# A change to a kernel

A Trainium2 kernel in raw Bass. Each change is traced through the code before it is run; then its result is given, and at the end why.

## The inputs

From the reference program:

~~~python
kernel_name = 'mk_adaln_d2_jaxref_r8_0090d8'
~~~

The reference program's inputs, by name, type and shape:

~~~text
L0_attn_x: float32 [8, 512, 256]
L0_attn_Wq: float32 [16, 256, 16]
L0_attn_bq: float32 [16, 16]
L0_attn_Wk: float32 [4, 256, 16]
L0_attn_bk: float32 [4, 16]
L0_attn_Wv: float32 [4, 256, 16]
L0_attn_bv: float32 [4, 16]
L0_ffn_gate_w: float32 [64, 256]
L0_ffn_gate_bias: float32 [64]
L0_ffn_w_up_shared: float32 [256, 512]
L0_ffn_w_down_shared: float32 [512, 256]
L0_ffn_w1_experts: float32 [64, 256, 128]
L0_ffn_w2_experts: float32 [64, 128, 256]
L0_c: float32 [8, 256]
L0_wmod: float32 [256, 1536]
L1_attn_Wq: float32 [256, 256]
L1_attn_Wk: float32 [64, 256]
L1_attn_Wv: float32 [64, 256]
L1_attn_memory: float32 [64, 64]
L1_attn_memory_norm: float32 [64, 1]
L1_attn_memory_weight: float32 [1]
L1_ffn_router_w: float32 [32, 256]
L1_ffn_e_bias: float32 [32]
L1_ffn_W_gate: float32 [32, 256, 128]
L1_ffn_W_up: float32 [32, 256, 128]
L1_ffn_W_down: float32 [32, 128, 256]
L1_ffn_shared_gate: float32 [256, 256]
L1_ffn_shared_up: float32 [256, 256]
L1_ffn_shared_down: float32 [256, 256]
L1_c: float32 [8, 256]
L1_wmod: float32 [256, 1536]
~~~

## The kernel

This version passes the check below. Parts that the changes do not touch are left out, as marked.

~~~python
from contextlib import ExitStack
import numpy as np
import concourse.bass as bass
from concourse import mybir
F32 = mybir.dt.float32
BF16 = mybir.dt.bfloat16
I32 = mybir.dt.int32
ALU = mybir.AluOpType
ACT = mybir.ActivationFunctionType
AX = mybir.AxisListType
P = 128
B, S, C = 8, 512, 256
T = B * S
NT = T // P
QB = S // P
CC = C // P
NEG = -1.0e30
EPS = 1e-5
VW = 32
MROW = 96
KROWS = MROW + 3
NBUF = 4
PAIRS6 = [(0, 0), (0, 1), (1, 0), (1, 1), (0, 2), (2, 0)]
PAIRS9 = PAIRS6 + [(1, 2), (2, 1), (2, 2)]
ATT = [dict(g=4, d=16, pairs=PAIRS6, causal=True, scale=0.25),
# ... lines 26 to 30 left out
    def __init__(self, engine, sem, base=0):
        self.engine, self.sem, self.base, self.n = engine, sem, base, 0
# ... lines 33 to 36 left out
def setup(nc, mem, A):
    sb, d = mem.sb, mem.dram
    mem.ident = sb("ident", [P, P], F32)
    mem.identb = sb("identb", [P, P], BF16)
    mem.mask_q = sb("mask_q", [P, P], BF16)
    mem.mask_k = sb("mask_k", [P, P], BF16)
    mem.before = sb("before", [P, P], BF16)
    mem.onesb = sb("onesb", [P, P], BF16)
    mem.modT = sb("modT", [P, 2, 6 * CC, B], F32)
    mem.wq0 = sb("wq0", [P, CC, C], F32)
    mem.wk0 = sb("wk0", [P, CC, 64], F32)
    mem.wv0 = sb("wv0", [P, CC, 64], F32)
    mem.bq0 = sb("bq0", [P, CC], F32)
    mem.bk0 = sb("bk0", [64, 1], F32)
    mem.bv0 = sb("bv0", [P, 64], F32)
    mem.gbias = [sb("gbias0", [P, 64], F32), sb("gbias1", [P, 32], F32)]
    mem.wmem = sb("wmem", [P, 2], F32)
    mem.memr = sb("memr", [P, 2, 65], F32)
    turned = [("gwT", A["L0_ffn_gate_w"], 64), ("wqT", A["L1_attn_Wq"], 256), ("wkT", A["L1_attn_Wk"], 64),
# ... lines 56 to 59 left out
        mem.named[name] = sb(name, [P, CC, rows], F32)
    blocks = [(name, src, r, min(P, rows - r)) for name, src, rows in turned for r in range(0, rows, P)]
    NBK = len(blocks)
    mem.mod_d = d("mod_d", [2, B, 6 * C], F32)
# ... lines 64 to 207 left out
def prime(nc, sems):
    with nc.Block() as block:
        @block.gpsimd
        def _(pool):
            for sem in sems:
                nc.gpsimd.sem_inc(sem, 1)
def projections(nc, mem, l, x_src):
    a = ATT[l]
    G, D, R = a["g"], a["d"], len(a["pairs"])
# ... lines 217 to 221 left out
    with ExitStack() as c:
        def sb(n, s, t):
            return c.enter_context(nc.sbuf_tensor(f"{n}_a{l}", s, t))
        def sem(n):
            return mem.sem(f"a{l}_{n}")
# ... lines 227 to 247 left out
        x_in, var_ok, rstd_ok, xn_ok, turned, h_ok = (sem(n) for n in ("x_in", "var", "rstd", "xn", "turned", "h"))
        proj, q_full, part1, rest1, part2, part3 = (sem(n) for n in ("proj", "full", "p1", "r1", "p2", "p3"))
        v_ok, stored, own, low_ok, exp_ok, elu_ok, mem_ps, mem_ok, vset, st2 = (
            sem(n) for n in ("v", "stored", "own", "low", "exp", "elu", "memps", "mem", "vset", "pst"))
# ... lines 252 to 268 left out
        def _(v):
# ... lines 270 to 272 left out
            V.memset(vs[:, :, :, D:D + 1], 1.0).then_inc(vset, 1)
            v.wait_ge(vset, 2)
            with V.Fori(0, B) as b:
# ... lines 276 to 286 left out
                v.wait_ge(turned, b * CC + 1)
                for i in range(QB):
                    V.tensor_scalar(xn[:, i, :], x4[:, i, :], mv[:, i, 0:1], rstd[:, i:i + 1],
# ... lines 290 to 296 stand in the diff
                    n = P if m < 2 else GD
                    v.wait_ge(part1, b * 3 + m + 1)
                    V.tensor_tensor(rest[0:n, m, :], full[0:n, m, :], parts[0:n, m, 0, :], ALU.subtract).then_inc(rest1, 1)
                v.wait_ge(proj, b * 4 + 4 + 1)
                v.wait_ge(stored, b * 16 * NST + 1)
                o = vs[:, :, :, 0:D]
                i = ps_v[:, 0:QB * GD].rearrange("p (i g d) -> p i g d", g=G, d=D)
# ... lines 304 to 308 left out
                last.then_inc(v_ok, 1)
                for m in range(3):
                    n = P if m < 2 else GD
                    v.wait_ge(part2, b * 3 + m + 1)
                    V.tensor_tensor(parts[0:n, m, 2, :], rest[0:n, m, :], parts[0:n, m, 1, :], ALU.subtract).then_inc(part3, 1)
                if l == 1:
# ... lines 315 to 318 left out
                    V.tensor_scalar(elu[:, :, :], elu[:, :, :], -1.0, None, ALU.add).then_inc(elu_ok, 1)
                    for m in range(CC):
                        v.wait_ge(mem_ps, b * CC + m + 1)
                        for h in range(2):
# ... lines 323 to 329 stand in the diff
                                last = V.scalar_tensor_tensor(
                                    out=amem[:, i, qn * 64:(qn + 1) * 64], in0=ps_m[:, i // 2, i % 2, 65 * h:65 * h + 64],
                                    scalar=mem.wmem[:, 0:1], in1=rden[:, i, h:h + 1].to_broadcast([P, 64]),
                                    op0=ALU.mult, op1=ALU.mult)
                        last.then_inc(mem_ok, 1)
        @block.scalar
        def _(s):
            with nc.scalar.Fori(0, B) as b:
                s.wait_ge(stored, b * 16 * NST + 1)
                s.wait_ge(part3, b * 3 + 1)
# ... lines 340 to 352 stand in the diff
                    s.wait_ge(rest1, b * 3 + m + 1)
                    nc.scalar.activation(parts[0:n, m, 1, :], rest[0:n, m, :], ACT.Copy).then_inc(part2, 1)
                if l == 1:
                    s.wait_ge(low_ok, b + 1)
# ... lines 357 to 363 stand in the diff
                            n = 2 * m + half_m
                            dst = q_stack[bass.ds(b, 1), :, r * D:(r + 1) * D, :, :]
# ... lines 366 to 370 left out
                    s.dma_start(k_stack[bass.ds(b, 1), :, r * D:(r + 1) * D, :].rearrange("b g d s -> (b g) d s"),
                                parts[0:GD, 2, kp, :]).then_inc(stored, 16)
                s.dma_start(v_blocks[bass.ds(b, 1)].rearrange("b g p i w -> (b p) i g w"), vs[:, :, :, :]).then_inc(stored, 16)
                if l == 1:
                    s.wait_ge(mem_ok, b * 4 + 4 + 1)
# ... lines 376 to 378 left out
        def _(t):
            with nc.tensor.Fori(0, B) as b:
                t.wait_ge(xn_ok, b * QB + QB + 1)
                t.wait_ge(h_ok, b * CC + 1)
                for cc in range(CC):
                    for i in range(QB):
                        last = nc.tensor.transpose(ps_t[:, cc, i * P:(i + 1) * P], xn[:, i, cc * P:(cc + 1) * P], mem.ident[:, :])
                    last.then_inc(turned, 1)
                t.wait_ge(h_ok, b * CC + CC + 1)
                t.wait_ge(q_full, b * 3 + 1)
                t.wait_ge(v_ok, b + 1)
                for m in range(3):
# ... lines 391 to 394 left out
                    last.then_inc(proj, 1)
                for i in range(QB):
                    for cc in range(CC):
                        last = nc.tensor.matmul(ps_v[:, i * GD:(i + 1) * GD], hT[:, cc, i * P:(i + 1) * P], wv[:, cc, :],
# ... lines 399 to 405 stand in the diff
                            last = nc.tensor.matmul(ps_m[:, i // 2, i % 2, 0:130], elu[:, m, i * P:(i + 1) * P],
                                                    mem.memr[:, :, :].rearrange("p a n -> p (a n)"), start=True, stop=True)
                        last.then_inc(mem_ps, 1)
def attention(nc, mem, l):
    a = ATT[l]
    G, D, R, causal, scale = a["g"], a["d"], len(a["pairs"]), a["causal"], a["scale"]
    RD, U, NI = R * D, B * G, B * G // NBUF
# ... lines 413 to 416 left out
    with ExitStack() as c:
        def sb(n, s, t):
            return c.enter_context(nc.sbuf_tensor(f"{n}_b{l}", s, t))
        def sem(n):
            return mem.sem(f"b{l}_{n}")
        qs = [sb(f"qs{k}", [P, 4, S], BF16) for k in range(NBUF)]
        ks = [sb(f"ks{k}", [P, S], BF16) for k in range(NBUF)]
        vb = [sb(f"vb{k}", [P, QB, VW], F32) for k in range(NBUF)]
        pt = sb("pt", [P, 2, 4, S], F32)
        negmax = sb("negmax", [P, 2, 4, QB], F32)
        mparts = sb("mparts", [16, 3, P], BF16)
        mrest = sb("mrest", [16, P], F32)
        oT = sb("oT", [P, S], F32)
# ... lines 430 to 443 stand in the diff
            for k in range(NBUF):
                slot(k, 0, k, True, False)
            with engine.Fori(1, NI - 1) as it:
                for k in range(NBUF):
                    slot(it * NBUF + k, it, k, False, False)
            for k in range(NBUF):
                slot(U - NBUF + k, NI - 1, k, False, True)
        def ahead(it, k, n):
            return (k + n) % NBUF, it + (k + n) // NBUF
# ... lines 453 to 455 left out
        def _(sp):
            def load(u, k):
                sp.dma_start(qs[k][0:RD, :, :].rearrange("r j s -> r (j s)"), q_stack[bass.ds(u, 1)].rearrange("u r n -> (u r) n")).then_inc(ld[k], 16)
                sp.dma_start(ks[k][0:RD, :], k_stack[bass.ds(u, 1)].rearrange("u r n -> (u r) n")).then_inc(ld[k], 16)
                sp.dma_start(vb[k][:, :, :].rearrange("p i w -> p (i w)"), v_blocks[bass.ds(u, 1)].rearrange("u r n -> (u r) n")).then_inc(ld[k], 16)
            def max_rows(k):
                for p in range(3):
                    sp.dma_start(qs[k][MROW + p:MROW + p + 1, :, :].rearrange("a j (i q) -> a (j i) q", q=P),
                                 mparts[:, p, :]).then_inc(mrow[k], 16)
            def store(u, k):
                sp.dma_start(out_d[bass.ds(u, 1)].rearrange("u p n -> (u p) n"),
                             o_out[:, k % 2].rearrange("p i j d -> p (i j d)")).then_inc(o_stored[k % 2], 16)
# ... lines 468 to 488 stand in the diff
        @block.gpsimd
        def _(pool):
            for k in range(NBUF):
                nc.gpsimd.memset(qs[k][:, :, :], 0.0).then_inc(cleared, 1)
                nc.gpsimd.memset(ks[k][:, :], 0.0).then_inc(cleared, 1)
            pool.wait_ge(cleared, 2 * NBUF)
            for k in range(NBUF):
# ... lines 496 to 501 stand in the diff
                    lo, hi = cols(s)
                    if not (first and k == 0 and s < 2):
                        sc.wait_ge(pv_done, g - 1)
                    for pair in range(2):
# ... lines 506 to 587 stand in the diff
                for j in range(4):
# ... lines 589 to 629 stand in the diff
            slots(nc.tensor, slot)
            turn_out(U - 1)
def after_attention(nc, mem, l, x_src):
    G, D = ATT[l]["g"], ATT[l]["d"]
    E = MOE[l]["e"]
    HC = 4 if l == 0 else 2
    router = mem.named["gwT"] if l == 0 else mem.named["rwT"]
    with ExitStack() as c:
        def sb(n, s, t):
            return c.enter_context(nc.sbuf_tensor(f"{n}_c{l}", s, t))
        def sem(n):
            return mem.sem(f"c{l}_{n}")
# ... lines 642 to 646 left out
        t4 = sb("t4", [P, QB, C], F32)
# ... lines 648 to 668 left out
        (x_in, rows_in, w_in, own, x1_ok, var_ok, rstd_ok, xn_ok, turned, h_ok, hrow_ok, logit, ex_ok, score_ok,
         hid_ps, act_ok, hid_ok, down_ps, base_ok, h_st, base_st, init) = (
            sem(n) for n in ("x", "rows", "w", "own", "x1", "var", "rstd", "xn", "turned", "h", "hrow", "logit",
# ... lines 672 to 677 left out
        def _(sp):
# ... lines 679 to 681 left out
            with nc.sync.Fori(0, B) as b:
                sp.wait_ge(x1_ok, b + 1)
# ... lines 684 to 689 left out
                sp.wait_ge(base_ok, b + 1)
# ... lines 691 to 693 left out
        def _(pool):
            g = nc.gpsimd
            g.memset(half[:, :], -0.5).then_inc(init, 1)
            pool.wait_ge(init, 1)
            with g.Fori(0, B) as b:
# ... lines 699 to 703 left out
                g.tensor_tensor(hrows[:, :, :], xn[:, :, :], rows[:, 1, :].unsqueeze(1).to_broadcast([P, QB, C]), ALU.mult).then_inc(hrow_ok, 1)
                pool.wait_ge(hrow_ok, b * 2 + 1 + 1)
                g.tensor_tensor(hrows[:, :, :], hrows[:, :, :], rows[:, 0, :].unsqueeze(1).to_broadcast([P, QB, C]), ALU.add).then_inc(hrow_ok, 1)
        @block.vector
        def _(v):
            V = nc.vector
            with V.Fori(0, B) as b:
                do = Chain(v, own, b * K_OWN)
                v.wait_ge(base_ok, b + 1)
                v.wait_ge(x_in, (b + 1) * 16 * NL)
                if l == 0:
                    for i in range(QB):
                        last = V.tensor_tensor(t4[:, i, :].rearrange("p (g n) -> p g n", g=G), att[:, :, i, :],
                                               gate[:, :].rearrange("p (g n) -> p g n", g=G), ALU.mult)
                    do(last)
                else:
                    do(V.tensor_scalar(att[:, :, :, :], att[:, :, :, :], mem.wmem[:, 1:2], None, ALU.mult))
                    for i in range(QB):
                        last = V.tensor_tensor(t4[:, i, :].rearrange("p (j g d) -> p j g d", j=4, g=G),
                                               att[:, :, i, :].rearrange("p g (j d) -> p j g d", j=4),
                                               amem[:, i, :].rearrange("p (j g d) -> p j g d", j=4, g=G), ALU.add)
# ... lines 725 to 731 stand in the diff
                V.memset(mark[:, :], 0.0)
# ... lines 733 to 738 left out
                for i in range(QB):
                    V.tensor_scalar(xn[:, i, :], x1[:, i, :], mv[:, i, 0:1], rstd[:, i:i + 1],
                                    ALU.subtract, ALU.mult).then_inc(xn_ok, 1)
                for cc in range(CC):
# ... lines 743 to 749 stand in the diff
                    for h in range(HC):
# ... lines 751 to 757 stand in the diff
                    V.tensor_tensor(hid[:, :, :], hid[:, :, :], ps_u[:, 2:4, :], ALU.mult).then_inc(hid_ok, 1)
# ... lines 759 to 761 left out
                do(V.tensor_tensor(t4[:, :, :], ps_t[:, :, :].rearrange("p a (i c) -> p (a i) c", c=C),
                                   rows[:, 2, :].unsqueeze(1).to_broadcast([P, QB, C]), ALU.mult))
                V.tensor_tensor(base[:, :, :], t4[:, :, :], x1[:, :, :], ALU.add).then_inc(base_ok, 1)
                assert do.n == K_OWN
        @block.scalar
        def _(s):
            A = nc.scalar.activation
            with nc.scalar.Fori(0, B) as b:
                s.wait_ge(logit, b + 1)
                s.wait_ge(score_ok, b + 1)
                A(ex[:, :, :], ps_l[:, 0:QB * E].rearrange("p (i e) -> p i e", e=E), ACT.Exp, scale=-1.0).then_inc(ex_ok, 1)
                if l == 0:
                    s.wait_ge(hid_ok, b * HC + 1)
                    for h in range(HC):
                        s.wait_ge(hid_ps, b * HC + h + 1)
                        A(sig[:, h, :], ps_u[:, h, :], ACT.Relu).then_inc(act_ok, 1)
                else:
                    s.wait_ge(hid_ok, b + 1)
                    s.wait_ge(hid_ps, b * HC + HC)
# ... lines 781 to 787 stand in the diff
        @block.tensor
        def _(t):
            mm = nc.tensor.matmul
            if l == 0:
                t.wait_ge(w_in, 32)
            with nc.tensor.Fori(0, B) as b:
                t.wait_ge(base_ok, b + 1)
                t.wait_ge(xn_ok, b * QB + QB)
                for cc in range(CC):
                    for i in range(QB):
                        last = nc.tensor.transpose(ps_t[:, cc, i * P:(i + 1) * P], xn[:, i, cc * P:(cc + 1) * P], mem.ident[:, :])
                    last.then_inc(turned, 1)
                t.wait_ge(h_ok, b * CC + CC)
                t.wait_ge(ex_ok, b + 1)
# ... lines 802 to 805 left out
                t.wait_ge(act_ok, (b * HC if l == 0 else b) + 1)
# ... lines 807 to 818 left out
def routing(nc, mem, l):
    m = MOE[l]
    E, N, K, GS = m["e"], m["n"], m["k"], m["e"] // m["n"]
    with ExitStack() as c:
        def sb(n, s, t=F32):
            return c.enter_context(nc.sbuf_tensor(f"{n}_d{l}", s, t))
        def sem(n):
            return mem.sem(f"d{l}_{n}")
        biased = sb("biased", [P, NT, E])
        hi = [sb(f"hi{k}", [P, NT * N, GS // 2]) for k in range(2)]
        lo = [sb(f"lo{k}", [P, NT * N, GS // 2]) for k in range(2)]
# ... lines 830 to 853 left out
        own, init, picked, counted, listed, eid_ok, eid_st = (sem(n) for n in ("own", "init", "picked", "counted", "listed", "eid", "eidst"))
# ... lines 855 to 858 left out
        def _(pool):
            g = nc.gpsimd
            g.memset(lower[:, :, :], 1.0).then_inc(init, 1)
            pool.wait_ge(init, 1)
            g.affine_select(out=lower[:, :, :], in_=lower[:, :, :], compare_op=ALU.is_gt, fill=0.0, base=0,
                            pattern=[[1, N], [-1, N]], channel_multiplier=0).then_inc(init, 1)
            g.iota(tix[:, :], pattern=[[P, 2]], base=0, channel_multiplier=1, allow_small_or_imprecise_dtypes=True).then_inc(init, 1)
            g.iota(ebase[:, 0, :], pattern=[[m["cap"] or 0, E]], base=0, channel_multiplier=0, allow_small_or_imprecise_dtypes=True).then_inc(init, 1)
# ... lines 867 to 889 left out
        def _(v):
# ... lines 891 to 893 left out
            sc = mem.scores[:, :, 0:E]
# ... lines 895 to 1004 left out
def experts_any(nc, mem):
    TL, E = MOE[0]["tiles"], MOE[0]["e"]
    assert TL % 4 == 0
    with ExitStack() as c:
        def sb(n, s, t=F32):
            return c.enter_context(nc.sbuf_tensor(f"{n}_e0", s, t))
        def sem(n):
            return mem.sem(f"e0_{n}")
# ... lines 1013 to 1020 left out
        ps_x = c.enter_context(nc.psum_tensor("ps_x_e0", [P, 2, 512], F32))
        ps_h = c.enter_context(nc.psum_tensor("ps_h_e0", [P, 2, 512], F32))
        ps_r = c.enter_context(nc.psum_tensor("ps_r_e0", [P, 2, 512], F32))
        ps_y = c.enter_context(nc.psum_tensor("ps_y_e0", [P, 2, 512], F32))
        x_in = [sem(f"x{k}") for k in range(4)]
# ... lines 1026 to 1032 stand in the diff
        w1_d = mem.A["L0_ffn_w1_experts"].rearrange("e (c p) i -> p e c i", p=P)
        w2_d = mem.A["L0_ffn_w2_experts"].rearrange("e i c -> i e c")
        def slots(engine, slot):
            for k in range(4):
                slot(k, 0, k)
            with engine.Fori(1, TL // 4) as it:
                for k in range(4):
                    slot(it * 4 + k, it, k)
# ... lines 1041 to 1045 left out
        def _(sp):
# ... lines 1047 to 1055 left out
            def slot(s, it, k):
                if stage(s, 0) and (not isinstance(s, int) or s + 3 < TL):
                    if not (isinstance(s, int) and s < 1):
# ... lines 1059 to 1065 stand in the diff
            with nc.sync.Fori(1, TL // 4 - 1) as it:
                for k in range(4):
                    slot(it * 4 + k, it, k)
            for k in range(7):
                slot(TL - 4 + k, TL // 4 - 1 + k // 4, k % 4)
            for k in range(4):
                sp.wait_ge(y_st[k], 16 * (TL // 4) + 1)
        @block.tensor
        def _(t):
            mm = nc.tensor.matmul
            t.wait_ge(t_in, 16)
            t.wait_ge(w_in, 16 * 3 * (E // 8))
            def slot(s, it, k):
                if stage(s, 3):
                    n = s - 3
# ... lines 1081 to 1087 stand in the diff
                    q = (k - 2) % 2
                    t.wait_ge(r_ok, s - 1)
                    nc.tensor.transpose(ps_r[:, q, 0:P], r[:, q, :], mem.ident[:, :]).then_inc(r_turned, 1)
                if stage(s, 1):
                    e = nc.tensor.value_load(table[0:1, bass.ds(s - 1, 1)], min_val=0, max_val=E - 1)
                    q = (k - 1) % 2
                    t.wait_ge(xT_ok, s)
                    for cc in range(CC):
                        last = mm(ps_h[:, q, 0:P], xT[:, q, cc * P:(cc + 1) * P], w1[:, bass.ds(e, 1), cc, :].rearrange("p e c -> p (e c)"),
                                  start=(cc == 0), stop=(cc == CC - 1))
                    last.then_inc(h_ps, 1)
                if stage(s, 0):
                    t.wait_ge(x_in[k], it * 16 + 16)
                    for cc in range(CC):
                        last = nc.tensor.transpose(ps_x[:, k % 2, cc * P:(cc + 1) * P], xin[:, k, cc * P:(cc + 1) * P], mem.ident[:, :])
                    last.then_inc(x_turned, 1)
            slots(nc.tensor, slot)
        @block.vector
        def _(v):
            V = nc.vector
            def slot(s, it, k):
                if stage(s, 3):
                    v.wait_ge(y_ps, s - 2)
                    if not (isinstance(s, int) and s - 3 < 4):
                        v.wait_ge(y_st[(k - 3) % 4], (it - (1 if k < 3 else 0)) * 16 + 1)
                    V.tensor_copy(y[:, (k - 3) % 4, :], ps_y[:, (k - 3) % 2, 0:C]).then_inc(y_ok, 1)
                if stage(s, 0):
                    v.wait_ge(x_turned, s + 1)
                    if not (isinstance(s, int) and s < 2):
                        v.wait_ge(h_ps, s - 1)
                    V.tensor_copy(xT[:, k % 2, :], ps_x[:, k % 2, 0:C]).then_inc(xT_ok, 1)
# ... lines 1119 to 1121 left out
            def slot(s, it, k):
                if stage(s, 2):
                    q = (k - 2) % 2
                    a.wait_ge(r_turned, s - 1)
                    if not (isinstance(s, int) and s - 2 < 2):
                        a.wait_ge(y_ps, s - 3)
                    nc.scalar.activation(aT[:, q, :], ps_r[:, q, 0:P], ACT.Square).then_inc(aT_ok, 1)
                if stage(s, 1):
                    q = (k - 1) % 2
                    a.wait_ge(h_ps, s)
                    if not (isinstance(s, int) and s - 1 < 2):
                        a.wait_ge(r_turned, s - 2)
                    nc.scalar.activation(r[:, q, :], ps_h[:, q, 0:P], ACT.Relu).then_inc(r_ok, 1)
            slots(nc.scalar, slot)
def experts_capped(nc, mem):
    E, CAP = MOE[1]["e"], MOE[1]["cap"]
    R2 = CAP - P
    with ExitStack() as c:
        def sb(n, s, t=F32):
            return c.enter_context(nc.sbuf_tensor(f"{n}_e1", s, t))
        def sem(n):
            return mem.sem(f"e1_{n}")
        NB = 4
# ... lines 1145 to 1157 left out
        y_st = [sem(f"yst{k}") for k in range(2)]
        own, x_turned, xT_ok, g_ps, sig_ok, a_ok, y_ps, y_ok = (sem(n) for n in ("own", "xturn", "xT", "g", "sig", "a", "yps", "y"))
# ... lines 1160 to 1162 left out
        A = mem.A
        def slots(engine, slot, lead=0):
# ... lines 1165 to 1183 left out
            def slot(s, it, k):
                if not isinstance(s, int) or s + 2 < E:
                    if not (isinstance(s, int) and s < 2):
                        sp.wait_ge(y_ps, s - 1)
                    load(s + 2, (k + 2) % 4)
            slots(nc.sync, slot)
        @block.tensor
        def _(t):
            mm = nc.tensor.matmul
            def slot(s, it, k):
                if stage(s, 2):
                    q, b = k % 2, (k - 2) % 4
                    t.wait_ge(a_ok, s - 1)
                    if not (isinstance(s, int) and s - 2 < 2):
                        t.wait_ge(y_ok, s - 3)
                    mm(ps_y[:, q, 0:C], aT[:, q, 0:P], wd[:, b, :], start=True, stop=True)
                    mm(ps_y[0:R2, q, C:2 * C], aT[:, q, P:CAP], wd[:, b, :], start=True, stop=True, skip_group_check=True).then_inc(y_ps, 1)
                if stage(s, 1):
                    q, b = (k - 1) % 2, (k - 1) % 4
                    t.wait_ge(xT_ok, s)
                    for n in range(2):
                        for cc in range(CC):
                            last = mm(ps_g[:, q, n * CAP:(n + 1) * CAP], wgu[:, b, n, cc, :], xT[:, q, cc, :], start=(cc == 0), stop=(cc == CC - 1))
                    last.then_inc(g_ps, 1)
                if stage(s, 0):
                    q = k % 2
                    t.wait_ge(ld[k], it * 80 + 80)
                    for cc in range(CC):
                        nc.tensor.transpose(ps_x[:, q, cc * CAP:cc * CAP + P], xa[:, k, cc * P:(cc + 1) * P], mem.ident[:, :])
                        last = nc.tensor.transpose(ps_x[:, q, cc * CAP + P:(cc + 1) * CAP], xb[0:R2, k, cc * P:(cc + 1) * P], mem.ident[0:R2, 0:R2])
                    last.then_inc(x_turned, 1)
# ... lines 1215 to 1218 left out
            def slot(s, it, k):
                if stage(s, 0):
                    v.wait_ge(x_turned, s + 1)
                    if not (isinstance(s, int) and s < 2):
                        v.wait_ge(g_ps, s - 1)
                    V.tensor_copy(xT[:, k % 2, :, :], ps_x[:, k % 2, 0:CC * CAP].rearrange("p (c n) -> p c n", n=CAP)).then_inc(xT_ok, 1)
                if stage(s, 1):
                    q = (k - 1) % 2
                    n = s - 1
                    v.wait_ge(sig_ok, s)
                    do = Chain(v, own, n * 3)
                    do(V.tensor_scalar(sig[:, :], sig[:, :], 1.0, None, ALU.add))
                    do(V.reciprocal(sig[:, :], sig[:, :]))
                    do(V.tensor_tensor(gu[:, :], ps_g[:, q, 0:CAP], sig[:, :], ALU.mult))
                    if not (isinstance(s, int) and n < 2):
                        v.wait_ge(y_ps, s - 2)
                    V.tensor_tensor(aT[:, q, :], gu[:, :], ps_g[:, q, CAP:2 * CAP], ALU.mult).then_inc(a_ok, 1)
# ... lines 1236 to 1238 left out
            def slot(s, it, k):
                if stage(s, 2):
                    q = k % 2
                    a.wait_ge(y_ps, s - 1)
                    if not (isinstance(s, int) and s - 2 < 2):
                        a.wait_ge(y_st[q], (it * 2 + k // 2 - 1) * 32)
                    nc.scalar.activation(y[:, q, 0, :], ps_y[:, q, 0:C], ACT.Copy)
                    nc.scalar.activation(y[0:R2, q, 1, :], ps_y[0:R2, q, C:2 * C], ACT.Copy).then_inc(y_ok, 1)
                    a.wait_ge(y_ok, s - 1)
                    a.dma_start(ys[bass.ds(s - 2, 1), 0:P].rearrange("e r c -> (e r) c"), y[:, q, 0, :]).then_inc(y_st[q], 16)
                    a.dma_start(ys[bass.ds(s - 2, 1), P:CAP].rearrange("e r c -> (e r) c"), y[0:R2, q, 1, :]).then_inc(y_st[q], 16)
                if stage(s, 1):
                    q = (k - 1) % 2
                    a.wait_ge(g_ps, s)
                    if not (isinstance(s, int) and s - 1 < 1):
                        a.wait_ge(a_ok, s - 1)
                    nc.scalar.activation(sig[:, :], ps_g[:, q, 0:CAP], ACT.Exp, scale=-1.0).then_inc(sig_ok, 1)
# ... lines 1256 to 1258 left out
def combine(nc, mem, l, dst):
    K = MOE[l]["k"]
    with ExitStack() as c:
        def sb(n, s, t=F32):
            return c.enter_context(nc.sbuf_tensor(f"{n}_f{l}", s, t))
        def sem(n):
            return mem.sem(f"f{l}_{n}")
        NB = 4
# ... lines 1267 to 1273 left out
        st = [sem(f"st{k}") for k in range(NB)]
        own, done, gates = sem("own"), sem("done"), sem("gates")
# ... lines 1276 to 1318 left out
def clear_slots(nc, mem):
    with ExitStack() as c:
        zero = c.enter_context(nc.sbuf_tensor("zero", [P, 16 * C], F32))
        cleared = mem.sem("z_cleared")
# ... lines 1323 to 1335 left out
class Memory:
# ... lines 1337 to 1340 left out
    def sem(self, name):
        self.sems.append(self.nc.alloc_semaphore(name))
        return self.sems[-1]
# ... lines 1344 to 1351 left out
        mem = Memory(nc, ctx)
        mem.A = A
        mem.q_stack = [mem.dram(f"q_stack{l}", [B, a["g"], len(a["pairs"]) * a["d"], 4, S], BF16) for l, a in enumerate(ATT)]
        mem.k_stack = [mem.dram(f"k_stack{l}", [B, a["g"], len(a["pairs"]) * a["d"], S], BF16) for l, a in enumerate(ATT)]
        mem.v_blocks = [mem.dram(f"v_blocks{l}", [B, a["g"], P, QB, VW], F32) for l, a in enumerate(ATT)]
        mem.att_d = [mem.dram(f"att_d{l}", [B, a["g"], P, QB * 4 * a["d"]], F32) for l, a in enumerate(ATT)]
        mem.amem_d = mem.dram("amem_d", [B, S, C], F32)
        mem.h_d = mem.dram("h_d", [B, S, C], F32)
        mem.base_d = mem.dram("base_d", [B, S, C], F32)
        mem.x2_d = mem.dram("x2_d", [B, S, C], F32)
        mem.xs_d = mem.dram("xs_d", [SLOTS[0] + 1, C], F32)
        mem.ys_d = mem.dram("ys_d", [SLOTS[0] + 1, C], F32)
        mem.eid_d = mem.dram("eid_d", [MOE[0]["tiles"]], I32)
        mem.scores = mem.sb("scores", [P, NT, 64], F32)
        mem.wk = mem.sb("wk", [P, NT, 8], F32)
        mem.gidx = mem.sb("gidx", [P, NT, 8], I32)
        mem.zeroed = ctx.enter_context(nc.semaphore("zeroed"))
        mem.zero_count = 16 * (SLOTS[0] // (16 * P) + 2)
# ... lines 1370 to 1384 left out
def kernel(**inputs):
# ... lines 1386 to 1391 left out
    for name, value in inputs.items():
        a = _np.ascontiguousarray(value)
        arrays[f"in_{name}"] = a
        A[name] = nc.dram_tensor(f"in_{name}", a.shape, _mybir.dt.from_np(a.dtype), kind="ExternalInput").ap()
# ... lines 1396 to 1399 left out
~~~

## The check

Each version is built for the chip and then run in the instruction-level simulator with its race detector on. The run must end, and the outputs must be finite and agree with the reference within bounds. A version can fail by a data race, a semaphore race, a deadlock, NaN or inf, wrong values, a read of memory that it has not written, or a refusal by the build. The simulator fills memory that was never written with NaN and refuses most reads of bytes that still belong to an earlier tile.

## Change 1, to the kernel above

~~~diff
--- before.py
+++ after.py
@@ -290,7 +290,7 @@
                                     ALU.subtract, ALU.mult).then_inc(xn_ok, 1)
                 v.wait_ge(proj, b * 4 + 1)
                 for cc in range(CC):
-                    v.wait_ge(turned, b * CC + cc + 1 + 1)
+                    v.wait_ge(turned, b * CC + cc + 2)
                     V.tensor_scalar(hT[:, cc, :], ps_t[:, cc, :], mem.modT[:, l, 2 + cc, bass.ds(b, 1)],
                                     mem.modT[:, l, 0 + cc, bass.ds(b, 1)], ALU.mult, ALU.add).then_inc(h_ok, 1)
                 for m in range(3):
@@ -323,7 +323,7 @@
                             den = ps_m[:, :, :, :].rearrange("p a i n -> p (a i) n")[:, :, 65 * h + 64]
                             last = V.reciprocal(rden[:, :, h], den)
                         last.then_inc(mem_ok, 1)
-                        v.wait_ge(mem_ok, b * 4 + 2 * m + 1 + 1)
+                        v.wait_ge(mem_ok, b * 4 + 2 * m + 2)
                         for i in range(QB):
                             for h in range(2):
                                 qn = 2 * m + h
@@ -340,13 +340,13 @@
                 s.wait_ge(elu_ok, b * l + 1)
                 for m in range(3):
                     n = P if m < 2 else GD
-                    s.wait_ge(proj, b * 4 + m + 1 + 1)
+                    s.wait_ge(proj, b * 4 + m + 2)
                     bias = (mem.bq0[:, m:m + 1] if m < 2 else mem.bk0[:, :]) if l == 0 else 0.0
                     if l == 0:
                         nc.scalar.activation(full[0:n, m, :], ps_q[0:n, m, :], ACT.Identity, bias=bias).then_inc(q_full, 1)
                     else:
                         nc.scalar.activation(full[0:n, m, :], ps_q[0:n, m, :], ACT.Copy).then_inc(q_full, 1)
-                    s.wait_ge(q_full, b * 3 + m + 1 + 1)
+                    s.wait_ge(q_full, b * 3 + m + 2)
                     nc.scalar.activation(parts[0:n, m, 0, :], full[0:n, m, :], ACT.Copy).then_inc(part1, 1)
                 for m in range(3):
                     n = P if m < 2 else GD
@@ -357,7 +357,7 @@
                     nc.scalar.activation(low[:, :, :], low[:, :, :], ACT.Exp).then_inc(exp_ok, 1)
                 s.wait_ge(part2, b * 3 + 3)
                 s.wait_ge(part3, b * 3 + 3 + 1)
-                s.wait_ge(v_ok, b + 1 + 1)
+                s.wait_ge(v_ok, b + 2)
                 for r, (qp, kp) in enumerate(a["pairs"]):
                     for m in range(CC):
                         for half_m in range(2):
@@ -399,7 +399,7 @@
                                                 start=(cc == 0), stop=(cc == CC - 1))
                 last.then_inc(proj, 1)
                 if l == 1:
-                    t.wait_ge(elu_ok, b + 1 + 1)
+                    t.wait_ge(elu_ok, b + 2)
                     for m in range(CC):
                         t.wait_ge(mem_ok, b * 4 + 2 * m + 1)
                         for i in range(QB):
@@ -430,14 +430,18 @@
         rsum = sb("rsum", [P, QB, 4], F32)
         o_out = sb("o_out", [P, 2, QB, 4, D], F32)
         st = c.enter_context(nc.psum_tensor(f"st_b{l}", [P, 4, 512], F32))
-        mx = c.enter_context(nc.psum_tensor(f"mx_b{l}", [P, 2, 512], F32))
+        side = c.enter_context(nc.psum_tensor(f"side_b{l}", [P, 3, 512], F32))
         pv = c.enter_context(nc.psum_tensor(f"pv_b{l}", [P, 512], F32))
-        turn = c.enter_context(nc.psum_tensor(f"turn_b{l}", [P, 512], F32))
         ld = [sem(f"loaded{k}") for k in range(NBUF)]
         mrow = [sem(f"mrow{k}") for k in range(NBUF)]
-        mx_done, reduced, st_done, exp_done, pv_done = (sem(n) for n in ("mx", "red", "st", "exp", "pv"))
-        m_turned, m_ready, own, evac, o_turned, o_ready_pre, o_ready, init, cleared = (
-            sem(n) for n in ("mT", "mready", "own", "evac", "oT", "rsum", "oready", "init", "cleared"))
+        mx_done, items, st_done, exp_done, pv_done = (sem(n) for n in ("mx", "items", "st", "exp", "pv"))
+        m_turned, own, evac, o_turned, quotients, init, cleared = (
+            sem(n) for n in ("mT", "own", "evac", "oT", "rsum", "init", "cleared"))
+        ITEMS, TURN_MAX, TURN_OUT = 18, 4, 13
+        def item(u, pos):
+            return (u + 2) * ITEMS + pos
+        def score_pos(s, j):
+            return s * 4 + j + (1 if s > 0 else 0) + (1 if s > 2 else 0)
         o_stored = [sem(f"ostored{k}") for k in range(2)]
         block = c.enter_context(nc.Block())
         def slots(engine, slot):
@@ -468,21 +472,21 @@
             sp.wait_ge(init, NBUF)
             for k in range(NBUF):
                 load(k, k)
-            sp.wait_ge(m_ready, 1)
+            sp.wait_ge(items, item(-1, TURN_MAX) + 1)
             max_rows(0)
             def slot(u, it, k, first, last):
                 k1, _ = ahead(it, k, 1)
                 if not (last and k == NBUF - 1):
-                    sp.wait_ge(m_ready, u + 2)
+                    sp.wait_ge(items, item(u, TURN_MAX) + 1)
                     max_rows(k1)
                 if not (first and k == 0):
-                    sp.wait_ge(o_ready, u)
+                    sp.wait_ge(items, item(u, TURN_OUT) + 1)
                     store(u - 1, (k - 1) % NBUF)
                 if not last:
                     sp.wait_ge(pv_done, u * QB + QB)
                     load(u + NBUF, k)
             slots(nc.sync, slot)
-            sp.wait_ge(o_ready, U)
+            sp.wait_ge(items, item(U, TURN_OUT) + 1)
             store(U - 1, NBUF - 1)
             for k in range(2):
                 sp.wait_ge(o_stored[k], 8 * U)
@@ -496,6 +500,11 @@
                 nc.gpsimd.memset(ks[k][96:128, :], 1.0).then_inc(init, 1)
         @block.scalar
         def _(sc):
+            def evacuate(u, fresh):
+                sc.wait_ge(pv_done, u * QB + QB)
+                if not fresh:
+                    sc.wait_ge(o_turned, u)
+                nc.scalar.activation(oT[:, :], pv[:, :], ACT.Copy).then_inc(evac, 1)
             def slot(u, it, k, first, last):
                 for s in range(QB):
                     g = u * QB + s
@@ -506,82 +515,85 @@
                         sc.wait_ge(st_done, g * 2 + pair + 1)
                         nc.scalar.activation(pt[:, s % 2, 2 * pair:2 * pair + 2, lo:hi], st[:, 2 * pair:2 * pair + 2, lo:hi],
                                              ACT.Exp, scale=scale).then_inc(exp_done, 1)
+                    if s == 0 and not (first and k == 0):
+                        evacuate(u - 1, first and k == 1)
             slots(nc.scalar, slot)
+            evacuate(U - 1, False)
         @block.vector
         def _(v):
             V = nc.vector
-            def reduce_max(vu, k, s):
+            def reduce_max(vu, k, s, j):
                 w = (s + 1) * P if causal else S
-                for j in range(4):
-                    n = vu * 16 + s * 4 + j
-                    v.wait_ge(mx_done, n + 1)
-                    V.tensor_reduce(negmax[:, k % 2, j, s:s + 1], mx[:, j % 2, 0:w], axis=AX.X, op=ALU.max, negate=True).then_inc(reduced, 1)
-            def split_max(u, it, k, never_sent):
+                v.wait_ge(mx_done, vu * 16 + s * 4 + j + 1)
+                V.tensor_reduce(negmax[:, k % 2, j, s:s + 1], side[:, score_pos(s, j) % 3, 0:w],
+                                axis=AX.X, op=ALU.max, negate=True).then_inc(items, 1)
+            def split_max(u, it, k, fresh):
+                m = side[0:16, TURN_MAX % 3, 0:P]
                 v.wait_ge(m_turned, u + 1)
-                if not never_sent:
+                if not fresh:
                     kp, ip = (k - 1) % NBUF, it - (1 if k == 0 else 0)
                     v.wait_ge(mrow[kp], ip * 48 + 48)
                 do = Chain(v, own, u * 3)
-                do(V.tensor_copy(mparts[:, 0, :], turn[0:16, 0:P]))
-                do(V.tensor_tensor(mrest[:, :], turn[0:16, 0:P], mparts[:, 0, :], ALU.subtract))
+                do(V.tensor_copy(mparts[:, 0, :], m))
+                do(V.tensor_tensor(mrest[:, :], m, mparts[:, 0, :], ALU.subtract))
                 do(V.tensor_copy(mparts[:, 1, :], mrest[:, :]))
-                V.tensor_tensor(mparts[:, 2, :], mrest[:, :], mparts[:, 1, :], ALU.subtract).then_inc(m_ready, 1)
-            def evacuate(u):
-                v.wait_ge(pv_done, u * QB + QB)
-                V.tensor_copy(oT[:, :], pv[:, :]).then_inc(evac, 1)
+                V.tensor_tensor(mparts[:, 2, :], mrest[:, :], mparts[:, 1, :], ALU.subtract).then_inc(items, 1)
             def finish(u, it, k, early):
                 v.wait_ge(o_turned, u + 1)
                 if not early:
                     v.wait_ge(o_stored[k % 2], it * 32 + 16 * (k // 2))
-                t4 = turn[:, :].rearrange("p (i j w) -> p i j w", i=QB, w=VW)
-                V.reciprocal(rsum[:, :, :], t4[:, :, :, D]).then_inc(o_ready_pre, 1)
-                v.wait_ge(o_ready_pre, u + 1)
+                t4 = side[:, TURN_OUT % 3, :].rearrange("p (i j w) -> p i j w", i=QB, w=VW)
+                V.reciprocal(rsum[:, :, :], t4[:, :, :, D]).then_inc(quotients, 1)
+                v.wait_ge(quotients, u + 1)
                 V.tensor_tensor(o_out[:, k % 2], t4[:, :, :, 0:D],
-                                rsum[:, :, :].unsqueeze(3).to_broadcast([P, QB, 4, D]), ALU.mult).then_inc(o_ready, 1)
-            for vu in range(2):
-                for s in range(QB):
-                    reduce_max(vu, vu, s)
-                if vu == 0:
-                    split_max(0, 0, 0, True)
-            def slot(u, it, k, first, last):
+                                rsum[:, :, :].unsqueeze(3).to_broadcast([P, QB, 4, D]), ALU.mult).then_inc(items, 1)
+            def slot(u, it, k, first, last, lead=False):
                 k1, i1 = ahead(it, k, 1)
                 k2, i2 = ahead(it, k, 2)
                 for s in range(QB):
-                    if s == 0 and not (first and k == 0):
-                        evacuate(u - 1)
                     if not (last and k >= NBUF - 2):
-                        reduce_max(u + 2, k2, s)
-                    if s == 0 and not (last and k == NBUF - 1):
-                        split_max(u + 1, i1, k1, False)
-                    if s == 2 and not (first and k == 0):
-                        finish(u - 1, it - (1 if k == 0 else 0), (k - 1) % NBUF, first and k < 3)
+                        for j in range(4):
+                            reduce_max(u + 2, k2, s, j)
+                    else:
+                        V.sem_inc(items, 4)
+                    if s == 0:
+                        if (lead and u == -2) or (last and k == NBUF - 1):
+                            V.sem_inc(items, 1)
+                        else:
+                            split_max(u + 1, 0 if lead else i1, 0 if lead else k1, lead)
+                    if s == 2:
+                        if lead or (first and k == 0):
+                            V.sem_inc(items, 1)
+                        else:
+                            finish(u - 1, it - (1 if k == 0 else 0), (k - 1) % NBUF, first and k < 3)
+            for u in (-2, -1):
+                slot(u, 0, u % NBUF, False, False, True)
             slots(V, slot)
-            evacuate(U - 1)
+            V.sem_inc(items, TURN_OUT)
             finish(U - 1, NI - 1, NBUF - 1, False)
         @block.tensor
         def _(t):
             mm = nc.tensor.matmul
-            def max_scores(vu, k, s, static):
+            def max_scores(vu, k, s, j, static):
                 w = (s + 1) * P if causal else S
-                for j in range(4):
-                    n = vu * 16 + s * 4 + j
-                    if not (static and n < 2):
-                        t.wait_ge(reduced, n - 1)
-                    last = mm(mx[:, j % 2, 0:w], qs[k][0:MROW, j, s * P:(s + 1) * P], ks[k][0:MROW, 0:w], start=True, stop=not causal)
-                    if causal:
-                        last = mm(mx[:, j % 2, s * P:w], mem.identb[:, :], mem.mask_q[:, :], start=False, stop=True)
-                    last.then_inc(mx_done, 1)
-            def key_scores(u, k, s, static):
+                n = item(vu - 2, score_pos(s, j))
+                if not (static and n < 3):
+                    t.wait_ge(items, n - 2)
+                bank = score_pos(s, j) % 3
+                last = mm(side[:, bank, 0:w], qs[k][0:MROW, j, s * P:(s + 1) * P], ks[k][0:MROW, 0:w], start=True, stop=not causal)
+                if causal:
+                    last = mm(side[:, bank, s * P:w], mem.identb[:, :], mem.mask_q[:, :], start=False, stop=True)
+                last.then_inc(mx_done, 1)
+            def key_scores(u, k, s, pair, static):
                 lo, hi = cols(s)
                 g = u * QB + s
-                for pair in range(2):
-                    if not (static and g < 1):
-                        t.wait_ge(exp_done, g * 2 + pair - 1)
-                    for j in (2 * pair, 2 * pair + 1):
-                        last = mm(st[:, j, lo:hi], ks[k][0:KROWS, s * P:(s + 1) * P], qs[k][0:KROWS, j, lo:hi], start=True, stop=not causal)
-                        if causal:
-                            last = mm(st[:, j, lo:lo + P], mem.identb[:, :], mem.mask_k[:, :], start=False, stop=True)
-                    last.then_inc(st_done, 1)
+                if not (static and g < 1):
+                    t.wait_ge(exp_done, g * 2 + pair - 1)
+                for j in (2 * pair, 2 * pair + 1):
+                    last = mm(st[:, j, lo:hi], ks[k][0:KROWS, s * P:(s + 1) * P], qs[k][0:KROWS, j, lo:hi], start=True, stop=not causal)
+                    if causal:
+                        last = mm(st[:, j, lo:lo + P], mem.identb[:, :], mem.mask_k[:, :], start=False, stop=True)
+                last.then_inc(st_done, 1)
             def values(u, k, s):
                 lo, hi = cols(s)
                 t.wait_ge(exp_done, u * 2 * QB + 2 * s + 2)
@@ -589,41 +601,50 @@
                     last = mm(pv[32 * j:32 * j + VW, lo:hi], vb[k][:, s, :], pt[:, s % 2, j, lo:hi], start=(s == 0), stop=(s == QB - 1))
                 last.then_inc(pv_done, 1)
             def turn_max(u, k):
-                t.wait_ge(reduced, u * 16 + 16)
-                nc.tensor.transpose(turn[0:16, 0:P], negmax[:, k % 2].rearrange("p j s -> p (j s)"), mem.ident[:, :]).then_inc(m_turned, 1)
+                t.wait_ge(items, item(u - 1, TURN_MAX) - 2)
+                nc.tensor.transpose(side[0:16, TURN_MAX % 3, 0:P], negmax[:, k % 2].rearrange("p j s -> p (j s)"),
+                                    mem.ident[:, :]).then_inc(m_turned, 1)
             def turn_out(u):
                 t.wait_ge(evac, u + 1)
-                t.wait_ge(m_ready, u + 3) if not (isinstance(u, int) and u + 3 > U) else t.wait_ge(m_ready, U)
+                t.wait_ge(items, item(u + 1, TURN_OUT) - 2)
                 for i in range(QB):
-                    last = nc.tensor.transpose(turn[:, i * P:(i + 1) * P], oT[:, i * P:(i + 1) * P], mem.ident[:, :])
+                    last = nc.tensor.transpose(side[:, TURN_OUT % 3, i * P:(i + 1) * P], oT[:, i * P:(i + 1) * P], mem.ident[:, :])
                 last.then_inc(o_turned, 1)
             for vu in range(2):
                 t.wait_ge(ld[vu], 48)
                 for s in range(QB):
-                    max_scores(vu, vu, s, True)
-                if vu == 0:
-                    turn_max(0, 0)
+                    for j in range(4):
+                        max_scores(vu, vu, s, j, True)
+                    if vu == 1 and s == 0:
+                        turn_max(0, 0)
             t.wait_ge(mrow[0], 48)
-            key_scores(0, 0, 0, True)
+            for pair in range(2):
+                key_scores(0, 0, 0, pair, True)
             def slot(u, it, k, first, last):
                 k1, i1 = ahead(it, k, 1)
                 k2, i2 = ahead(it, k, 2)
+                ahead_max = not (last and k >= NBUF - 2)
+                ahead_keys = not (last and k == NBUF - 1)
                 for s in range(QB):
-                    if not (last and k >= NBUF - 2):
+                    if ahead_max:
                         if s == 0:
                             t.wait_ge(ld[k2], i2 * 48 + 48)
-                        max_scores(u + 2, k2, s, False)
-                    if s < QB - 1:
-                        key_scores(u, k, s + 1, False)
-                    elif not (last and k == NBUF - 1):
+                        max_scores(u + 2, k2, s, 0, False)
+                    if s == QB - 1 and ahead_keys:
                         t.wait_ge(mrow[k1], i1 * 48 + 48)
-                        key_scores(u + 1, k1, 0, False)
+                    for pair in range(2):
+                        if s < QB - 1:
+                            key_scores(u, k, s + 1, pair, False)
+                        elif ahead_keys:
+                            key_scores(u + 1, k1, 0, pair, False)
+                        if ahead_max:
+                            max_scores(u + 2, k2, s, 1 + pair, False)
                     if s == 0 and not (first and k == 0):
                         t.wait_ge(evac, u)
                     values(u, k, s)
+                    if ahead_max:
+                        max_scores(u + 2, k2, s, 3, False)
                     if s == 0 and not (last and k == NBUF - 1):
-                        if not (first and k == 0):
-                            t.wait_ge(o_ready, u - 1) if not (first and k == 1) else None
                         turn_max(u + 1, k1)
                     if s == 2 and not (first and k == 0):
                         turn_out(u - 1)
@@ -725,7 +746,7 @@
                     do(last)
                     do(V.tensor_tensor(t4[:, :, :], t4[:, :, :], gate[:, :].unsqueeze(1).to_broadcast([P, QB, C]), ALU.mult))
                 V.tensor_tensor(x1[:, :, :], x4[:, :, :], t4[:, :, :], ALU.add).then_inc(x1_ok, 1)
-                v.wait_ge(x1_ok, b + 1 + 1)
+                v.wait_ge(x1_ok, b + 2)
                 for i in range(QB):
                     last = V.bn_stats(stats[:, i, :], x1[:, i, :])
                 do(last)
@@ -743,7 +764,7 @@
                     v.wait_ge(turned, b * CC + cc + 1)
                     V.tensor_scalar(hT[:, cc, :], ps_t[:, cc, :], mem.modT[:, l, 8 + cc, bass.ds(b, 1)],
                                     mem.modT[:, l, 6 + cc, bass.ds(b, 1)], ALU.mult, ALU.add).then_inc(h_ok, 1)
-                v.wait_ge(ex_ok, b + 1 + 1)
+                v.wait_ge(ex_ok, b + 2)
                 do(V.tensor_scalar(ex[:, :, :], ex[:, :, :], 1.0, None, ALU.add))
                 V.reciprocal(mem.scores[:, bass.ds(b * QB, QB), 0:E], ex[:, :, :]).then_inc(score_ok, 1)
                 if l == 0:
@@ -751,7 +772,7 @@
                         v.wait_ge(act_ok, b * HC + h + 1 + 1)
                         V.tensor_tensor(hid[:, h, :], sig[:, h, :], sig[:, h, :], ALU.mult).then_inc(hid_ok, 1)
                 else:
-                    v.wait_ge(act_ok, b + 1 + 1)
+                    v.wait_ge(act_ok, b + 2)
                     do(V.tensor_scalar(sig[:, :, :], sig[:, :, :], 1.0, None, ALU.add))
                     do(V.reciprocal(sig[:, :, :], sig[:, :, :]))
                     do(V.tensor_tensor(hid[:, :, :], ps_u[:, 0:2, :], sig[:, :, :], ALU.mult))
@@ -781,7 +802,7 @@
                     A(sig[:, :, :], ps_u[:, 0:2, :], ACT.Exp, scale=-1.0).then_inc(act_ok, 1)
                 s.wait_ge(hrow_ok, b * 2 + 2 + 1)
                 s.dma_start(mem.h_d[bass.ds(b, 1)].rearrange("b (i p) c -> (b p) i c", p=P), hrows[:, :, :]).then_inc(h_st, 16)
-                s.wait_ge(base_ok, b + 1 + 1)
+                s.wait_ge(base_ok, b + 2)
                 s.dma_start(mem.base_d[bass.ds(b, 1)].rearrange("b (i p) c -> (b p) i c", p=P), base[:, :, :]).then_inc(base_st, 16)
             s.wait_ge(h_st, 16 * B + 1)
             s.wait_ge(base_st, 16 * B + 1)
@@ -1026,7 +1047,7 @@
         y_st = [sem(f"yst{k}") for k in range(4)]
         w_in, t_in, x_turned, xT_ok, h_ps, r_ok, r_turned, aT_ok, y_ps, y_ok = (
             sem(n) for n in ("w", "t", "xturn", "xT", "h", "r", "rturn", "aT", "yps", "y"))
-        prime(nc, y_st)
+        prime(nc, y_st + [y_ok])
         block = c.enter_context(nc.Block())
         xs = mem.xs_d[1:1 + TL * P, :].rearrange("(t p) c -> t p c", p=P)
         ys = mem.ys_d[1:1 + TL * P, :].rearrange("(t p) c -> t p c", p=P)
@@ -1059,7 +1080,7 @@
                         sp.wait_ge(x_turned, s)
                     load(s + 3, (k + 3) % 4)
                 if stage(s, 3):
-                    sp.wait_ge(y_ok, s - 2)
+                    sp.wait_ge(y_ok, s - 2 + 1)
                     sp.dma_start(ys[bass.ds(s - 3, 1)].rearrange("t p c -> (t p) c"), y[:, (k - 3) % 4, :]).then_inc(y_st[(k - 3) % 4], 16)
             for k in range(4):
                 slot(k, 0, k)
@@ -1081,7 +1102,7 @@
                     e = nc.tensor.value_load(table[0:1, bass.ds(n, 1)], min_val=0, max_val=E - 1)
                     t.wait_ge(aT_ok, s - 2)
                     if not (isinstance(s, int) and n < 2):
-                        t.wait_ge(y_ok, s - 4)
+                        t.wait_ge(y_ok, s - 4 + 1)
                     q = (k - 3) % 2
                     mm(ps_y[:, q, 0:C], aT[:, q, :], w2[:, bass.ds(e, 1), :].rearrange("p e c -> p (e c)"), start=True, stop=True).then_inc(y_ps, 1)
                 if stage(s, 2):
~~~

### Trace

1. Hunks in order.
- Hunks at 290, 323, 340, 357, 399, 725, 743, 751, 781: `+ 1 + 1` becomes `+ 2`; same values.
- 430: `mx` and `turn` become `side` [P,3,512]; `reduced`, `m_ready`, `o_ready` merge into `items`; `item`, `score_pos` are added.
- 468: the sync waits move to `items`.
- 496, 506: `evacuate` moves to ScalarE; the vector slot is rewritten, with `V.sem_inc(items, ...)` fillers.
- 589: tensor waits move to `items`, `max_scores` is interleaved, `wait_ge(o_ready, u - 1)` is removed.
- 1026, 1059, 1081: `y_ok` is primed and two waits on it gain `+ 1`.

2. PSUM space: `st` 4, `side` 3, `pv` 1 make 8 banks, as did 4+2+1+1. ScalarE may read PSUM and write SBUF, so the moved copy is legal.

3. Positions per slot: s=0 gives 0..3, TURN_MAX 4, s=1 gives 5..8, s=2 gives 9..12, TURN_OUT 13, s=3 gives 14..17. As 18 % 3 = 0, the bank is the global position mod 3. The vector slot increments in that order: 4, 1, 4, 4, 1, 4. U = 32, NI = 8 in layer 0.

4. Tensor order in a slot at s=0: position 0, pair 0, position 1, pair 1, position 2, `values`, position 3, `turn_max` (4). Positions and `mx_done` numbers `vu*16 + s*4 + j + 1` stay in order. Position n waits `items >= n - 2`, meaning item n-3, the last reader of that bank, has incremented. For n=3, wait 1 is the reduce of bank 0. Position 7 needs 5, the `split_max` increment; the reads of `m` are chained by `do` before it. Position 16 needs 14, the `finish` increment, on the instruction that reads bank 1. This covers the removed `o_ready` wait.

5. `negmax` in `turn_max(u, k)`: the old wait `reduced >= u*16+16` demanded all 16 reduces. The new wait is `item(u-1, 4) - 2` = (u+1)*18+2. Unit u's reduces sit in vector slot u-2 and end at count (u+1)*18. For u=0: the wait is 20, the reduces end at 18. Closed. Overwriting: slot u writes `negmax[k2 % 2]`, last read by the transpose at slot u-1 position 4; those reduces wait `mx_done` of later matmuls, and follow `split_max`, which waited `m_turned`.

6. Lead slots: u=-2, k=2 gives k2=0; u=-1, k=3 gives k2=1, so the `negmax` parities are 0 and 1, matching `turn_max(0, 0)` and `turn_max(1, 1)`. `split_max(0,0,0,True)` runs at global position 22; sync waits `item(-1,4)+1` = 23. `Chain` bases u*3 are unchanged.

7. Moved `evacuate`. It waits `pv_done >= u*QB+QB`, then `o_turned >= u`, so `turn_out(u-1)` has read `oT`. `turn_out(u-1)` runs in tensor slot u at s=2; `evacuate(u)` runs in scalar slot u+1. For u=0 the condition `first and k == 1` skips the wait, correctly. Cycle test: tensor `wait_ge(evac, u)` in slot u follows `key_scores(u, k, 1, pair)`, which need `exp_done` g*2+pair-1 with g=4u+1, that is 8u+1 and 8u+2, the s=0 exps that precede `evacuate(u-1)`. `values(u-1, 3)` was issued in the previous slot. No cycle, and `pv` is rewritten only after `evac`.

8. The `V.sem_inc` fillers. The Trainium skill, "PSUM — Partial Sum Buffer", states that semaphore operations are sequencer-only, and that the sequencer waits only for earlier instructions to be dispatched, not completed; such an increment is no completion signal. So does a filler overtake a pending `then_inc(items, 1)`? In lead slot u=-2 the vector stream is: reduces 0..3, each behind `wait_ge(mx_done, ...)`, then `V.sem_inc(items, 1)` with no wait on `items` between. The filler can land while reduce 3 is still running, and nothing makes reduces 1 and 2 complete either.

9. Consequence on the tensor waits. Position 3 waits `items >= 1`, and reduce 3 needs `mx_done >= 4`, so the filler comes after that wait; value 1 is met only by reduce 0. Position 5 waits `items >= 3`, meant as reduce 2 finishing its read of bank 2. With reduces 0 and 1 done and reduce 2 in flight, the sequencer passes `mx_done >= 4`, dispatches reduce 3 and executes the filler: count 3. The matmul of position 5 may then write bank 2 under reduce 2's read. Position 6 waits `items >= 4`: met by reduces 0..3, or by reduces 0..2 plus the filler. In that case item 3 is reduce 3 reading bank 0, and position 6 writes bank 0. Both waits can be met by different increments, and no printed line orders the filler after the reduces.

10. The same pattern recurs at position 13 of slots -2, -1 and 0: position 14 waits 12 and position 15 waits 13 within the slot, each reachable through the filler while reduces 11 or 12 are pending.

11. The tail. Slots 30 and 31 use `V.sem_inc(items, 4)`. In slot 30, `split_max(31)` increments on its last `tensor_tensor`, and the filler of 4 follows at once; sync's wait `item(30,4)+1` can be met by that filler before `mparts[:, 2]` is written, so `max_rows` may send stale rows. Likewise `finish(29)` is followed by a filler of 4, which can release `store`. The totals still add up: after slot 31 the count is 34*18 = 612, plus 13 gives 625, `turn_out(31)` waits 623, `finish` gives 626 = `item(32,13)+1`. No deadlock follows from the counts.

12. `prime` also uses `sem_inc`, but in a block of its own before any other increment, so it has no pending increments to overtake. `y_ok` in `experts_any` starts at 1, and both printed waits gain 1: s=3 waits 2, the first copy. The `y_ok` of `experts_capped` is a separate semaphore. `cols` and the interior of `Chain` are left out.

13. Weighing. Bank indices, counts, PSUM space and the moved `evacuate` close. The open fault is the unordered fillers on `items`, present in the program on every schedule and first met in lead slot -2 of layer 0's attention, at waits 3 and 4. The root is a wait that different increments can meet; the PSUM overlap on `side` is its consequence, so it ranks second. The forecast is a semaphore race.

Verdict before the run: it fails with a semaphore race (chance of passing: 22 in 100).

### Result

The version failed with a semaphore race.

~~~text
SemaphoreRace: DVE (I-1540) increments semaphore 145:b0_items from 4 to 5 and is not ordered after PE (I-2309)'s wait for it >= 3, which can be met by DVE (I-1535) (incremented it to 2), DVE (I-1537) (incremented it to 3) and also by DVE (I-1535) (incremented it to 2) and this update: on hardware the wait may pass after either.
~~~

## Trying a fix

Steps 8 and 9 found it: I-1540 is the filler in lead slot -2, taking `items` from 4 to 5, and I-2309 is position 5's wait for 3. Each filler needs a wait for every earlier `items` count; the other three filler sites share the slip.

~~~diff
--- before.py
+++ after.py
@@ -556,7 +556,9 @@
                             reduce_max(u + 2, k2, s, j)
                     else:
+                        v.wait_ge(items, item(u, score_pos(s, 0)))
                         V.sem_inc(items, 4)
                     if s == 0:
                         if (lead and u == -2) or (last and k == NBUF - 1):
+                            v.wait_ge(items, item(u, TURN_MAX))
                             V.sem_inc(items, 1)
                         else:
@@ -564,4 +566,5 @@
                     if s == 2:
                         if lead or (first and k == 0):
+                            v.wait_ge(items, item(u, TURN_OUT))
                             V.sem_inc(items, 1)
                         else:
@@ -570,4 +573,5 @@
                 slot(u, 0, u % NBUF, False, False, True)
             slots(V, slot)
+            v.wait_ge(items, item(U, 0))
             V.sem_inc(items, TURN_OUT)
             finish(U - 1, NI - 1, NBUF - 1, False)
~~~

`item(u, pos)` is exactly the count before that position, so each filler follows all earlier increments and cannot replace one in a wait. The waited counts, 4 in lead slot -2 up to 612 before the last filler, come only from earlier Vector work, so no new cycle arises. All fillers have a static `u`. The remaining risk is a fault hidden behind this one, in the interleaved `side` banks or the moved `evacuate`; the recount found none. Chance of passing: 85 in 100.

The patched version passed the check.

The run confirms that the fillers, once ordered, leave no fault that the check finds; the patched version was not run on a chip. The patch cures the fault: each filler now supplies only its own positions' counts. It gives up Vector running ahead of its own unfinished work at the fillers, but no part of the change. All four added waits ran together, so none is proven alone. The try's "Each filler needs a wait" is stricter than the rule: a filler that directly follows a guarded filler, such as the last one of 13, has no `then_inc` increment in between to wait for.

## Why change 1 failed

The trace found this fault. The deciding rule is that an increment which a wait did not count is safe when it is ordered after the wait, or after the increments that the wait counted; the bare filler was ordered after neither.

Before the change there were no fillers: `reduced`, `m_ready` and `o_ready` rose only by `then_inc` on the instruction that did the work.

On a chip, when the timing falls so (not run), the matmul may write bank 2 under the reduce's read, which the Trainium skill's page "PSUM — Partial Sum Buffer" describes as a collision error with wrong data.

The trace in hindsight. The forecast was right. Steps 8 and 9 decided it, and both hold.

The fillers of steps 10 and 11 were not reported, but the patched version guards them with the same kind of wait. Step 4's chaining of the reads of `m` rested on the left-out interior of `Chain`; step 12's dismissal of `prime` rested on ordering between blocks, which no printed line shows. The passing run reported neither.

Step 4's reading of the wait for n - 2, that item n-3 has incremented, is false wherever a filler can stand in for that item, as step 9 shows for position 5. Step 5's "Closed", and with it step 13's "counts", is false for unit 31: `turn_max(31, 3)` waits for 578, and the bare filler of 4 at the start of slot 30 could stand in for the last two reduces of slot 29. The patch's wait for 576 before that filler shuts this out.

To carry over. When several semaphores are merged into one counter and skipped positions are filled with a bare `sem_inc`, check that each filler is ordered after the waits that it could meet, or after all earlier `then_inc` increments, for example by a wait for the count that they bring that semaphore to, earlier fillers included, or, where they are all on the same engine's compute instructions, by an explicit drain.
